# A change to a kernel

A Trainium2 kernel in raw Bass. Each change is traced through the code before it is run; then its result is given, and at the end why.

## The inputs

From the reference program:

~~~python
kernel_name = 'mk_adj_preln_d4_adj_64_ae8ba7'
~~~

The reference program's inputs, by name, type and shape:

~~~text
x: float32 [8192, 64]
adj: float32 [8192, 8192]
L0_gnn_W: float32 [2, 128, 64]
L1_gnn_t: float32 [1]
L2_gnn_W0: float32 [64, 64]
L2_gnn_b0: float32 [64]
L2_gnn_W1: float32 [64, 64]
L2_gnn_b1: float32 [64]
L2_gnn_W2: float32 [64, 64]
L2_gnn_b2: float32 [64]
L3_gnn_W: float32 [64, 64]
~~~

## The kernel

This version passes the check below. Parts that the changes do not touch are left out, as marked.

~~~python
from contextlib import ExitStack
import concourse.bass as bass
from concourse import mybir
F32 = mybir.dt.float32
I32 = mybir.dt.int32
ALU = mybir.AluOpType
ACT = mybir.ActivationFunctionType
AX = mybir.AxisListType.X
P = 128
D = 64
SW = 1024
NT = SW // P
NQ = 4
BANK = 512
NI = SW // BANK
SWEEPS = 7
EPS = 1e-5
F_CONST, B_CONST, R_CONST = 1.0, 0.1, 0.01
TINY = 1.1754944e-38
RSQRT_GUESS = float(0x5F3759DF)
TURNED = (1, 2)
BY_SQUARE = (4, 5, 6)
RING = 8
SQUARE = 32
def strip_of(k, s, T):
    return s if k in (1, 3, 5) else (T - 1) - s
def first_sweep(T, unit, post, turn):
    def block(kind, s, u, units=range(NQ)):
        for q in units:
            unit(kind, 1, s, u, q)
# ... lines 31 to 59 left out
HELD = (0, 1, 2, 3, 7)
def between(T, k, unit, post, turn):
    def some(d, units):
        for q in units:
            unit("diag", k, d, d, q)
    some(T - 3, (0,))
    post(k, T - 1)
    some(T - 3, (1, 2, 3))
    some(T - 2, (0, 1))
    some(T - 1, range(NQ))
    if k == 1:
        turn(2, 0)
    some(T - 2, (2, 3))
    post(k + 1, 0)
    some(T - 4, range(NQ))
def middle_sweep(T, k, unit, post, turn, degrees):
    for s in range(1, T):
        for u in range(s):
            for q in range(NQ):
                unit("shared", k, s, u, q)
                if s > 1 and u == 0 and q == 0:
                    post(k, s - 1)
                    if k == 2:
                        turn(2, s)
            if u == 0 and s == 1 and k == 2:
                turn(2, 1)
            if u == 0 and 3 <= s < T - 1:
                for q in range(NQ):
                    unit("diag", k, s - 3, s - 3, q)
        if k == 3 and s == 1:
            degrees()
def last_sweeps(T, unit, post):
    def block(kind, s, u, units=range(NQ)):
        for q in units:
            unit(kind, 6, s, u, q)
    block("shared", 1, 0)
    for s in range(2, T):
        block("shared", s, 0, (0,))
        post(6, s - 1)
        block("shared", s, 0, (1, 2, 3))
        for n in range(1, s):
            block("shared", s, n)
            if n == s - 1:
                block("diag", s - 2, s - 2)
            if s < T - 1 or n < s - 2:
                block("lower", n - 1, s - 1)
    block("lower", T - 4, T - 2, (0,))
    post(6, T - 1)
    block("lower", T - 4, T - 2, (1, 2, 3))
    block("lower", T - 3, T - 2)
    block("diag", T - 2, T - 2, (0, 1))
    block("lower", 0, T - 1)
    block("diag", T - 2, T - 2, (2, 3))
    for r in range(1, T - 1):
        block("lower", r, T - 1)
        post(7, r - 1)
    block("diag", T - 1, T - 1)
    post(7, T - 2)
    post(7, T - 1)
def graph_layers(nc, x, adj, wpairs, bias, eye, same, out):
    NTILES = x.shape[1]
    T = NTILES // NT
    assert adj.shape[0] == T * T * NQ and T == 8
    def strip(k, s):
        return strip_of(k, s, T)
    def nothing(*_):
        pass
    units = []
    def note(*key):
        units.append(key)
# ... lines 130 to 135 left out
    unit_no = {key: n for n, key in enumerate(units)}
    assert len(unit_no) == len(units)
    def done(key):
        return unit_no[key] + 1
    def block_done(kind, k, s, u):
        return done((kind, k, s, u, NQ - 1))
    def is_kept(key):
        return key[0] == "own" and key[2] in HELD
    loads = [key for key in units if not (key[0] == "diag" and key[1] == 1 and key[2] in HELD)]
    ring_loads = [key for key in loads if not is_kept(key)]
    ring_no = {key: n for n, key in enumerate(ring_loads)}
    kept_no = {key: n for n, key in enumerate(key for key in loads if is_kept(key))}
    def is_summed(key):
        kind, k, s, u, q = key
        return (k == 1 and (kind == "own" or kind == "shared" or (kind == "alone" and s > 0))
                or (kind, k, s) == ("shared", 2, T - 1))
    def is_squared(key):
        kind, k = key[:2]
        return (kind == "shared" and 3 <= k <= 6) or (kind == "diag" and k + 1 in BY_SQUARE)
    def only_squared(key):
        return is_squared(key) and not (key[0] == "shared" and key[1] in (3, 6))
    square_no = {key: n for n, key in enumerate(key for key in units if is_squared(key))}
    squares = list(square_no)
    eye_no = {key: n for n, key in enumerate(
        key for key in units if key[0] == "diag" and key[1] == 6)}
    folds = [key[:4] for key in units if key[4] == NQ - 1 and key[0] in ("diag", "lower")]
    fold_no = {key: n for n, key in enumerate(folds)}
    opened = [key[:4] for key in units if key[4] == 0 and key[0] in ("diag", "lower")]
    bank_of = {}
    for n, key in enumerate(opened):
        kind, k, s, u = key
# ... lines 167 to 173 left out
    for key in opened:
        before_in_bank[key] = in_bank.get(bank_of[key])
        in_bank[bank_of[key]] = key
    def kept_before(k, s):
        return (T - 1) * (k - 1) + s
    def strips_before(k, s):
        return T * (k - 1) + s
    def turns_before(k, s):
        return (T - 1) - s if k == 1 else T + s
    with ExitStack() as ctx:
        def sb(name, shape, dt=F32):
            return ctx.enter_context(nc.sbuf_tensor(name, shape, dt))
        def ps(name, shape):
            return ctx.enter_context(nc.psum_tensor(name, shape, F32))
        def sem(name):
            return ctx.enter_context(nc.semaphore(name))
        ring = sb("ring", [P, RING, 2, SW])
        extra = sb("extra", [P, NQ, 2, SW])
        vecs = sb("vecs", [P, NTILES, 2, D])
        resid = sb("resid", [P, NTILES, D])
        partial = sb("partial", [P, 2, T, BANK])
        row_sums = sb("row_sums", [P, 2, SW])
        row_fold = sb("row_fold", [P, SW])
        scratch = sb("scratch", [P, 3, BANK])
        sum_sb = sb("sum_sb", [P, BANK])
# ... lines 199 to 202 left out
        degree = sb("degree", [P, NTILES])
# ... lines 204 to 206 left out
        x_shift = dinv
# ... lines 208 to 214 left out
        ident = sb("ident", [P, P])
# ... lines 216 to 218 left out
        turn_ps = ps("turn_ps", [P, BANK])
        post_ps = ps("post_ps", [P, BANK])
        banks = [sum_ps[0][:, :], sum_ps[1][:, :], shared_ps[0][:, 0, :], shared_ps[0][:, 1, :]]
        NW = 4
        x_loaded = [sem("x_loaded_first"), sem("x_loaded_second"), sem("x_loaded_rest")]
        w_loaded = sem("w_loaded")
        ring_landed = [sem(f"ring_landed{c}") for c in range(RING)]
        extra_landed = [sem(f"extra_landed{q}") for q in range(NQ)]
        unit_done = sem("unit_done")
        squared = sem("squared")
        eye_added = sem("eye_added")
        vec_ready = sem("vec_ready")
# ... lines 231 to 235 left out
        rows_added = sem("rows_added")
        rows_folded = sem("rows_folded")
# ... lines 238 to 240 left out
        deg_copied = sem("deg_copied")
# ... lines 242 to 251 left out
        out_stored = sem("out_stored")
        def after(eng, sem, count):
            if count > 0:
                eng.wait_ge(sem, count)
        def slot_of(key):
            kind, k, s, u, q = key
            if kind == "diag" and k == 1 and s in HELD:
                key = ("own", 1, s, s, q)
            if is_kept(key):
                return extra[:, q], extra_landed[q], 16 * (kept_no[key] // NQ + 1)
            n = ring_no[key]
            return ring[:, n % RING], ring_landed[n % RING], 16 * (n // RING + 1)
        def square_slot(key):
            return extra[:, square_no[key] % NQ]
        rows_at = {}
        rows_of = [[] for _ in range(T + 1)]
        for key in units:
# ... lines 269 to 277 left out
        block = ctx.enter_context(nc.Block())
        @block.sync
        def _(sp):
            first = slice((T - 1) * NT, T * NT)
            sp.dma_start(resid[:, first, :], x[:, first, :]).then_inc(x_loaded[0], 16)
            def wait_for_slot(last):
                if is_kept(last):
                    sp.wait_ge(unit_done, done(("diag", 1, last[2], last[2], last[4])))
                elif only_squared(last):
                    sp.wait_ge(squared, square_no[last] + 1)
                else:
                    sp.wait_ge(unit_done, done(last))
                if last in rows_at:
                    sp.wait_ge(rows_added, rows_at[last])
            for key in loads:
                kind, k, s, u, q = key
                row, col = (s, u) if k == 1 else (strip(k, s), strip(k, u))
                slot, landed, _ = slot_of(key)
                if is_kept(key):
                    if kept_no[key] >= NQ:
                        wait_for_slot(list(kept_no)[kept_no[key] - NQ])
                elif ring_no[key] >= RING:
                    wait_for_slot(ring_loads[ring_no[key] - RING])
                sp.dma_start(slot.rearrange("p b i -> p (b i)"),
                             adj[(row * T + col) * NQ + q]).then_inc(landed, 16)
        @block.gpsimd
        def _(pool):
            pool.wait_ge(w_loaded, 16 * NW)
            for key in eye_no:
                q = key[4]
                slot, landed, count = slot_of(key)
                pool.wait_ge(landed, count)
                for b in range(2):
                    cols = slice((2 * q + b) * P, (2 * q + b + 1) * P)
                    nc.gpsimd.tensor_tensor(slot[:, b, cols], slot[:, b, cols], ident[:, :],
                                            ALU.add).then_inc(eye_added, 1)
        @block.scalar
        def _(act):
            for n, (lo, hi) in enumerate(((T - 2, T - 1), (0, T - 2))):
                act.dma_start(resid[:, lo * NT:hi * NT, :], x[:, lo * NT:hi * NT, :]).then_inc(
                    x_loaded[n + 1], 16)
            def load_constants():
                act.dma_start(ident[:, :], eye).then_inc(w_loaded, 16)
                act.dma_start(weights[:, :, :], wpairs).then_inc(w_loaded, 16)
                act.dma_start(same_row[:, :], same).then_inc(w_loaded, 16)
                act.dma_start(bias_sb[:, :, :], bias).then_inc(w_loaded, 16)
            def by_tile(n, func, done_sem, to, **how):
                for t in range((T - 1 - n) * NT, (T - n) * NT):
                    col = {name: v[:, t:t + 1] for name, v in how.items()}
                    last = nc.scalar.activation(to(t), resid[:, t, :], func, **col)
                last.then_inc(done_sem, 1)
            def add_up(n):
                if n < 3:
                    act.wait_ge(x_loaded[n], 16)
                by_tile(n, ACT.Copy, x_summed, lambda t: unused[:, t, :], accum_out=x_sum)
            def copy_turned(k, s):
                to = partial[:, 0, s, :] if k == 1 else turned_sb[:, :]
                act.wait_ge(turned, turns_before(k, s) + 1)
                if k == 2:
                    after(act, post_done, strips_before(k, s))
                nc.scalar.activation(to, turn_ps[:, :], ACT.Copy).then_inc(turn_copied, 1)
            add_up(1)
            for n in range(1, T):
                if n + 1 < T:
                    add_up(n + 1)
                act.wait_ge(mean_ready, n)
                by_tile(n, ACT.Square, x_squared, lambda t: unused_2[t], bias=neg_mean, accum_out=x_dev)
                act.wait_ge(scale_ready, n)
                by_tile(n, ACT.Relu, vec_ready, lambda t: vecs[:, t, 0, :], bias=x_shift,
                        scale=x_scale)
                if n == 1:
                    load_constants()
                else:
                    copy_turned(1, T + 1 - n)
            def keep(s):
                act.wait_ge(unit_done, block_done("shared", 1, s, s - 1))
                nc.scalar.activation(partial[:, 1, s, :], shared_ps[s % 2][:, 1, :],
                                     ACT.Copy).then_inc(partial_kept, 1)
            def take_sum(s):
                act.wait_ge(unit_done, block_done("own", 1, s, s))
                after(act, post_done, s)
                nc.scalar.activation(sum_sb[:, :], shared_ps[s % 2][:, 0, :],
                                     ACT.Copy).then_inc(sum_copied, 1)
            def post(k, s):
                i = strip(k, s)
                z = post_ps[:, :].rearrange("p (t d) -> p t d", d=D)
                act.wait_ge(post_done, strips_before(k, s) + 1)
                if k == 2:
                    after(act, resid_kept, s)
                for h in range(2):
                    half = slice(h * NT // 2, (h + 1) * NT // 2)
                    tiles = slice(i * NT + half.start, i * NT + half.stop)
                    if k == 1:
                        nc.scalar.activation(vecs[:, tiles, 1, :], z[:, half], ACT.Tanh).then_inc(
                            vec_ready if h else vec_begun, 1)
                    else:
                        nc.scalar.activation(new_x[:, half, :], z[:, half], ACT.Tanh).then_inc(
                            tanh_ready, 1)
            copy_turned(1, 1)
# ... lines 377 to 383 left out
                copy_turned(2, s)
                post(2, s)
            for key in squares:
                m = square_no[key]
                slot, landed, count = slot_of(key)
                act.wait_ge(landed, count)
                act.wait_ge(unit_done, done(squares[m - NQ]) if m >= NQ else
                            block_done("diag", 1, T - 1, T - 1))
                nc.scalar.activation(square_slot(key), slot, ACT.Square).then_inc(squared, 1)
            for s in range(T):
                tiles = slice(strip(7, s) * NT, (strip(7, s) + 1) * NT)
                act.wait_ge(vec_ready, strips_before(SWEEPS + 1, s) + 1)
                act.dma_start(out[:, tiles, :], resid[:, tiles, :]).then_inc(out_stored, 16)
            act.wait_ge(out_stored, 16 * T)
        @block.tensor
        def _(pe):
            waited = {}
            def upto(sem, count):
                if count > waited.get(sem.name, 0):
                    waited[sem.name] = count
                    pe.wait_ge(sem, count)
            def vectors_of(k, col, q):
                if k == 1:
                    upto(vec_ready, T - col)
                    return
                p = [strip(k - 1, s) for s in range(T)].index(col)
                if q < NQ // 2:
                    upto(vec_begun, strips_before(k - 1, p) + 1)
                else:
                    upto(vec_ready, strips_before(k, p) + 1)
            def shared(k, s, u, q):
                key = ("shared", k, s, u, q)
                col = strip(k, u)
                to = shared_ps[s % 2]
                opens, closes = (u, q) == (0, 0), (u, q) == (s - 1, NQ - 1)
                slot, landed, count = slot_of(key)
                if opens and s > 2:
                    upto(partial_kept, kept_before(k, s - 2))
                elif opens and k > 1:
                    upto(partial_kept, kept_before(k - 1, T - 2 if s == 2 else T - 1))
                    upto(folded, fold_no["diag", k - 1, T - 1, T - 1] + 1)
                if opens and k == 1:
                    upto(sum_copied, s - 1)
                elif opens and (k, s) == (2, 1):
                    upto(sum_copied, T)
                vectors_of(k, col, q)
                vectors_of(k + 1, col, q)
                if only_squared(key):
                    upto(squared, square_no[key] + 1)
                else:
                    pe.wait_ge(landed, count)
                    if is_squared(key):
                        upto(squared, square_no[key] + 1)
                direct = square_slot(key) if only_squared(key) else slot
                srcs = ((direct, square_slot(key)) if k == 3 else
                        (square_slot(key), slot) if k == 6 else (direct, direct))
                for b in range(2):
                    for g in range(2):
                        first = opens and b == 0 and not (g == 0 and k == 1 and s == 1)
                        for i in range(NI):
                            last = nc.tensor.matmul(
                                to[i * D:(i + 1) * D, g, :],
                                vecs[:, col * NT + 2 * q + b, (k - 1 + g) % 2, :],
                                srcs[g][:, b, i * BANK:(i + 1) * BANK], start=first,
                                stop=closes and b == 1 and not (g == 0 and k == 1),
                                skip_group_check=True)
                last.then_inc(unit_done, 1)
            def single(key, k, bank, col, opens, closes):
                q = key[4]
                slot, landed, count = slot_of(key)
                vectors_of(k, col, q)
                if only_squared(key):
                    upto(squared, square_no[key] + 1)
                    slot = square_slot(key)
                elif key in eye_no:
                    upto(eye_added, 2 * eye_no[key] + 2)
                elif not (key[0] == "diag" and key[1] == 1 and key[2] in HELD):
                    pe.wait_ge(landed, count)
                for b in range(2):
                    for i in range(NI):
                        last = nc.tensor.matmul(
                            bank[i * D:(i + 1) * D, :], vecs[:, col * NT + 2 * q + b, (k - 1) % 2, :],
                            slot[:, b, i * BANK:(i + 1) * BANK], start=opens and b == 0,
                            stop=closes and b == 1, skip_group_check=True)
                last.then_inc(unit_done, 1)
            at = [0]
            def unit(kind, k, s, u, q):
                key = (kind, k, s, u, q)
                assert unit_no[key] == at[0]
                at[0] += 1
                if kind == "shared":
                    shared(k, s, u, q)
                elif kind in ("alone", "own"):
                    opens = s < 2 and (u, q) == (T - 1, 0)
                    single(key, 1, shared_ps[s % 2][:, 0, :], u, opens,
                           kind == "own" and q == NQ - 1)
                else:
                    if q == 0:
                        before = before_in_bank[key[:4]]
                        if before is not None:
                            upto(folded, fold_no[before] + 1)
                        if bank_of[key[:4]] >= 2:
                            upto(partial_kept, kept_before(k, T - 2))
                            if k == 1:
                                upto(sum_copied, T - 1)
                    single(key, k + 1, banks[bank_of[key[:4]]], strip(k, u), q == 0, q == NQ - 1)
            def turn(k, s):
                i = strip(k, s)
                n = turns_before(k, s)
                if n == 0:
                    pe.wait_ge(w_loaded, 16 * NW)
                vectors_of(k, i, 0)
                vectors_of(k, i, NQ - 1)
                upto(turn_copied, n)
                for t in range(NT // 2):
                    for c in range(2):
                        last = nc.tensor.matmul(
                            turn_ps[c * D:(c + 1) * D, t * P:(t + 1) * P],
                            vecs[:, i * NT + c * NT // 2 + t, (k - 1) % 2, :], ident[:, :],
                            start=True, stop=True)
                last.then_inc(turned, 1)
            def degrees():
                pe.wait_ge(rows_parted, T + 2)
                upto(turn_copied, 2 * T)
                nc.tensor.matmul(turn_ps[:, 0:T * SW // SQUARE], same_row[:, :],
                                 row_parts[:, 0:T, :].rearrange("p s c -> p (s c)"),
                                 start=True, stop=True).then_inc(deg_done, 1)
            def post(k, s):
                i = strip(k, s)
                src = sum_sb[:, :]
                if k == 1:
                    upto(sum_copied, s + 1)
                elif k == 7 or s == 0:
                    src = partial[:, (k - 1) % 2, i, :]
                    upto(folded, 1 + max(fold_no[key] for key in folds
                                         if key[1] == k - 1 and strip(k - 1, key[2]) == i))
                else:
                    upto(sum_ready, kept_before(k, s) - (T - 1))
                if k in TURNED:
                    upto(turn_copied, turns_before(k, s) + 1)
                upto(vec_ready, T + strips_before(k, s))
                terms = [(src, weights[:, k - 1, :])]
                if k in TURNED:
                    turned_rows = partial[:, 0, s, :] if k == 1 else turned_sb[:, :]
                    terms.append((turned_rows, weights[:, SWEEPS + k - 1, :]))
                to = post_ps[:, :].rearrange("p (c t d) -> p t c d", c=2, d=D)
                for t in range(NT // 2):
                    for n, (rows, w) in enumerate(terms):
                        last = nc.tensor.matmul(to[:, t], rows[:, t * P:(t + 1) * P], w,
                                                start=n == 0, stop=n == len(terms) - 1,
                                                skip_group_check=True)
                last.then_inc(post_done, 1)
            first_sweep(T, unit, post, turn)
            between(T, 1, unit, post, turn)
# ... lines 538 to 542 left out
        def _(dve):
            n_steps = [0]
            def then(ins):
                n_steps[0] += 1
                ins.then_inc(step, 1)
                dve.wait_ge(step, n_steps[0])
            def spread(col, n=NT):
                return col.rearrange("p (t o) -> p t o", o=1).broadcast_to([P, n, D])
# ... lines 551 to 582 left out
            KEPT = {2: 0, 3: T, 6: 2 * T}
            def post(k, s):
                i = strip(k, s)
                strip_tiles = slice(i * NT, (i + 1) * NT)
                x_strip = resid[:, strip_tiles, :]
                z = post_ps[:, :].rearrange("p (t d) -> p t d", d=D)
                if k != 2:
                    dve.wait_ge(post_done, strips_before(k, s) + 1)
                dve.wait_ge(vec_ready, strips_before(k + 1, s))
                if k in KEPT:
                    after(dve, resid_kept, KEPT[k] + s)
                if k == 7:
                    if s == 0:
                        dve.wait_ge(resid_kept, 3 * T)
                    then(nc.vector.tensor_tensor(cen[:, :, :], z, spread(dinv[:, strip_tiles]),
                                                 ALU.mult))
                    nc.vector.tensor_tensor(x_strip, x_strip, cen[:, :, :],
                                            ALU.add).then_inc(vec_ready, 1)
                elif s == T - 1:
                    update(k, s, slice(0, NT), z, (vec_begun, vec_ready))
                else:
                    update(k, s, slice(0, NT // 2), z, (vec_begun,))
                    update(k, s, slice(NT // 2, NT), z, (vec_ready,))
                if k in KEPT:
                    nc.vector.tensor_copy(x_strip, new_x[:, :, :]).then_inc(resid_kept, 1)
            def update(k, s, half, z, dones):
                n = half.stop - half.start
                first = strip(k, s) * NT
                tiles = slice(first + half.start, first + half.stop)
                x_i, h_i = resid[:, tiles, :], vecs[:, tiles, 0, :]
                m = n // len(dones)
                v_next = [vecs[:, first + half.start + c * m:first + half.start + (c + 1) * m,
                               k % 2, :] for c in range(len(dones))]
                new, c1, c2 = new_x[:, half, :], cen[:, half, :], cen2[:, half, :]
                z_all, z = z, z[:, half]
                if k == 2:
                    dve.wait_ge(tanh_ready, 2 * s + half.stop // (NT // 2))
                    then(nc.vector.tensor_tensor(new, new, x_i, ALU.add))
                    norm(new, v_next, half, dones)
# ... lines 622 to 641 left out
            def fold(kind, k, s, u):
# ... lines 643 to 648 left out
                if (kind, s) == ("diag", 0):
                    nc.vector.tensor_copy(to, bank).then_inc(folded, 1)
                    return
                dve.wait_ge(partial_kept, kept_before(k, s))
                nc.vector.tensor_tensor(to, bank, to, ALU.add).then_inc(folded, 1)
            def take_sum(k, s):
                i = strip(k, s)
                dve.wait_ge(unit_done, block_done("shared", k, s, s - 1))
                dve.wait_ge(post_done, strips_before(k, s))
                dve.wait_ge(folded, fold_no["diag", k - 1, T - 1 - s, T - 1 - s] + 1)
                nc.vector.tensor_tensor(sum_sb[:, :], shared_ps[s % 2][:, 0, :],
                                        partial[:, (k - 1) % 2, i, :], ALU.add).then_inc(sum_ready, 1)
            def keep(k, s):
                nc.vector.tensor_copy(partial[:, k % 2, strip(k, s), :],
                                      shared_ps[s % 2][:, 1, :]).then_inc(partial_kept, 1)
            def add_rows(key):
                of_strip = rows_of[key[2] if key[1] == 1 else T]
                n = of_strip.index(key)
                if n == 0:
                    return
                slot, landed, count = slot_of(key)
                dve.wait_ge(landed, count)
                after(dve, rows_added, rows_at[key] - 1)
                first = row_sums[:, :, :]
                if n == 1:
                    first, landed, count = slot_of(of_strip[0])
                    dve.wait_ge(landed, count)
                    after(dve, rows_folded, (key[2] if key[1] == 1 else T))
                nc.vector.tensor_tensor(row_sums[:, :, :], first, slot, ALU.add).then_inc(
                    rows_added, 1)
            def fold_rows(s):
# ... lines 680 to 689 left out
                if s == T:
                    dve.wait_ge(rows_parted, T + 1)
                    nc.vector.tensor_tensor(row_parts[:, 0, :], row_parts[:, 0, :],
                                            row_parts[:, T, :], ALU.add).then_inc(rows_parted, 1)
            def copy_degrees():
                dve.wait_ge(deg_done, 1)
                squares_of = turn_ps[:, 0:T * SW // SQUARE].rearrange("p (t a) -> p t a", a=P // SQUARE)
                for a in range(P // SQUARE):
                    rows = slice(a * SQUARE, (a + 1) * SQUARE)
                    nc.vector.tensor_copy(degree[rows, :], squares_of[rows, :, a]).then_inc(
                        deg_copied, 1)
            def inverse_roots():
                deg, floor, y, t = (dtmp[:, c, :] for c in range(4))
                dve.wait_ge(deg_copied, P // SQUARE)
                then(nc.vector.tensor_scalar(deg, degree[:, :], 1.0, None, ALU.add))
                then(nc.vector.tensor_scalar(floor, deg, TINY, None, ALU.max))
                rsqrt(y, floor, t)
                then(nc.vector.scalar_tensor_tensor(out=dinv[:, :], in0=deg, scalar=0.0, in1=y,
                                                    op0=ALU.is_gt, op1=ALU.mult))
            def first_norm():
                tiles = slice((T - 1) * NT, T * NT)
                dve.wait_ge(x_loaded[0], 16)
                norm(resid[:, tiles, :], [vecs[:, tiles, 0, :]], slice(0, NT), (vec_ready,))
            def mean(n):
                tiles = slice((T - 1 - n) * NT, (T - n) * NT)
                dve.wait_ge(x_summed, n)
                nc.vector.tensor_scalar(neg_mean[:, tiles], x_sum[:, tiles], -1.0 / D, None,
                                        ALU.mult).then_inc(mean_ready, 1)
# ... lines 718 to 795 left out
def kernel(x, adj, L0_gnn_W, L1_gnn_t, L2_gnn_W0, L2_gnn_b0, L2_gnn_W1, L2_gnn_b1, L2_gnn_W2,
# ... lines 797 to 801 left out
    n = x.shape[0]
    t = n // SW
    a = {}
    a["x_rows"] = np.ascontiguousarray(np.asarray(x).reshape(n // P, P, D).transpose(1, 0, 2))
    a["adj_units"] = np.ascontiguousarray(
        np.asarray(adj).reshape(t, SW, t, NQ, 2, P).transpose(0, 2, 3, 5, 4, 1)).reshape(
            t * t * NQ, P, 2 * SW)
    w0 = np.asarray(L0_gnn_W)
    eye = np.eye(P, dtype=np.float32)
# ... lines 811 to 817 left out
        np.stack([np.asarray(b) for b in (L2_gnn_b0, L2_gnn_b1, L2_gnn_b2)]), (P, 3, D)))
    a["eye"] = eye
    a["same_rows"] = np.tile(eye[:SQUARE, :SQUARE], (P // SQUARE, P // SQUARE))
    nc = bacc.Bacc("TRN2", target_bir_lowering=False, num_devices=1)
    aps = [nc.dram_tensor(name, v.shape, mb.dt.float32, kind="ExternalInput").ap()
           for name, v in a.items()]
    out = nc.dram_tensor("out_rows", a["x_rows"].shape, mb.dt.float32, kind="ExternalOutput").ap()
    graph_layers(nc, *aps, out)
    r = run_bass_kernel_spmd(nc, [a], core_ids=[0])
    rows = r.results[0]["out_rows"]
    return np.ascontiguousarray(rows.transpose(1, 0, 2)).reshape(n, D)
~~~

## The check

Each version is built for the chip and then run in the instruction-level simulator with its race detector on. The run must end, and the outputs must be finite and agree with the reference within bounds. A version can fail by a data race, a semaphore race, a deadlock, NaN or inf, wrong values, a read of memory that it has not written, or a refusal by the build. The simulator fills memory that was never written with NaN and refuses most reads of bytes that still belong to an earlier tile.

## Change 1, to the kernel above

~~~diff
--- before.py
+++ after.py
@@ -20,7 +20,8 @@
 RSQRT_GUESS = float(0x5F3759DF)
 TURNED = (1, 2)
 BY_SQUARE = (4, 5, 6)
-RING = 8
+SLOTS = 13
+TWICE = (3, 6)
 SQUARE = 32
 def strip_of(k, s, T):
     return s if k in (1, 3, 5) else (T - 1) - s
@@ -63,6 +64,8 @@
         for q in units:
             unit("diag", k, d, d, q)
     some(T - 3, (0,))
+    if k in TWICE:
+        unit("again", k, T - 1, T - 2, NQ - 1)
     post(k, T - 1)
     some(T - 3, (1, 2, 3))
     some(T - 2, (0, 1))
@@ -72,11 +75,22 @@
     some(T - 2, (2, 3))
     post(k + 1, 0)
     some(T - 4, range(NQ))
+def twice(unit, k, s, u, q):
+    unit("shared", k, s, u, q)
+    if q > 0:
+        unit("again", k, s, u, q - 1)
+    elif u > 0:
+        unit("again", k, s, u - 1, NQ - 1)
+    elif s > 1:
+        unit("again", k, s - 1, s - 2, NQ - 1)
 def middle_sweep(T, k, unit, post, turn, degrees):
     for s in range(1, T):
         for u in range(s):
             for q in range(NQ):
-                unit("shared", k, s, u, q)
+                if k in TWICE:
+                    twice(unit, k, s, u, q)
+                else:
+                    unit("shared", k, s, u, q)
                 if s > 1 and u == 0 and q == 0:
                     post(k, s - 1)
                     if k == 2:
@@ -91,12 +105,15 @@
 def last_sweeps(T, unit, post):
     def block(kind, s, u, units=range(NQ)):
         for q in units:
-            unit(kind, 6, s, u, q)
+            if kind == "shared":
+                twice(unit, 6, s, u, q)
+            else:
+                unit(kind, 6, s, u, q)
     block("shared", 1, 0)
     for s in range(2, T):
-        block("shared", s, 0, (0,))
+        block("shared", s, 0, (0, 1))
         post(6, s - 1)
-        block("shared", s, 0, (1, 2, 3))
+        block("shared", s, 0, (2, 3))
         for n in range(1, s):
             block("shared", s, n)
             if n == s - 1:
@@ -104,8 +121,10 @@
             if s < T - 1 or n < s - 2:
                 block("lower", n - 1, s - 1)
     block("lower", T - 4, T - 2, (0,))
+    unit("again", 6, T - 1, T - 2, NQ - 1)
+    block("lower", T - 4, T - 2, (1,))
     post(6, T - 1)
-    block("lower", T - 4, T - 2, (1, 2, 3))
+    block("lower", T - 4, T - 2, (2, 3))
     block("lower", T - 3, T - 2)
     block("diag", T - 2, T - 2, (0, 1))
     block("lower", 0, T - 1)
@@ -139,25 +158,36 @@
         return unit_no[key] + 1
     def block_done(kind, k, s, u):
         return done((kind, k, s, u, NQ - 1))
-    def is_kept(key):
-        return key[0] == "own" and key[2] in HELD
-    loads = [key for key in units if not (key[0] == "diag" and key[1] == 1 and key[2] in HELD)]
-    ring_loads = [key for key in loads if not is_kept(key)]
-    ring_no = {key: n for n, key in enumerate(ring_loads)}
-    kept_no = {key: n for n, key in enumerate(key for key in loads if is_kept(key))}
     def is_summed(key):
         kind, k, s, u, q = key
         return (k == 1 and (kind == "own" or kind == "shared" or (kind == "alone" and s > 0))
                 or (kind, k, s) == ("shared", 2, T - 1))
     def is_squared(key):
         kind, k = key[:2]
-        return (kind == "shared" and 3 <= k <= 6) or (kind == "diag" and k + 1 in BY_SQUARE)
-    def only_squared(key):
-        return is_squared(key) and not (key[0] == "shared" and key[1] in (3, 6))
-    square_no = {key: n for n, key in enumerate(key for key in units if is_squared(key))}
-    squares = list(square_no)
+        return kind == "again" or (kind, k) in (("shared", 4), ("shared", 5)) or (
+            kind == "diag" and k + 1 in BY_SQUARE)
+    squares = [key for key in units if is_squared(key)]
+    square_no = {key: n for n, key in enumerate(squares)}
     eye_no = {key: n for n, key in enumerate(
         key for key in units if key[0] == "diag" and key[1] == 6)}
+    def load_of(key):
+        kind, k, s, u, q = key
+        if kind == "again":
+            return ("shared", k, s, u, q)
+        if kind == "diag" and k == 1 and s in HELD:
+            return ("own", 1, s, s, q)
+        return key
+    loads = [key for key in units if load_of(key) == key]
+    last_use = {load_of(key): key for key in units}
+    ROWS = SLOTS - 1
+    free_at = [-SLOTS + n for n in range(SLOTS - 1)] + [done(("diag", 2, T - 4, T - 4, NQ - 1))]
+    slot_no, landing, had_slot, loads_in = {}, {}, {}, [[] for _ in range(SLOTS)]
+    for key in loads:
+        slot_no[key] = c = free_at.index(min(free_at))
+        free_at[c] = done(last_use[key])
+        had_slot[key] = loads_in[c][-1] if loads_in[c] else None
+        loads_in[c].append(key)
+        landing[key] = 16 * len(loads_in[c])
     folds = [key[:4] for key in units if key[4] == NQ - 1 and key[0] in ("diag", "lower")]
     fold_no = {key: n for n, key in enumerate(folds)}
     opened = [key[:4] for key in units if key[4] == 0 and key[0] in ("diag", "lower")]
@@ -174,6 +204,13 @@
     for key in opened:
         before_in_bank[key] = in_bank.get(bank_of[key])
         in_bank[bank_of[key]] = key
+    def roles(kind, k):
+        if k not in TWICE:
+            return (0, 1)
+        return (0,) if (kind == "shared") == (k == 3) else (1,)
+    def role_done(k, g, s):
+        return max(block_done(kind, k, s, s - 1) for kind in ("shared", "again")
+                   if (kind, k, s, s - 1, 0) in unit_no and g in roles(kind, k))
     def kept_before(k, s):
         return (T - 1) * (k - 1) + s
     def strips_before(k, s):
@@ -187,12 +224,11 @@
             return ctx.enter_context(nc.psum_tensor(name, shape, F32))
         def sem(name):
             return ctx.enter_context(nc.semaphore(name))
-        ring = sb("ring", [P, RING, 2, SW])
-        extra = sb("extra", [P, NQ, 2, SW])
+        slots = sb("slots", [P, SLOTS, 2, SW])
         vecs = sb("vecs", [P, NTILES, 2, D])
         resid = sb("resid", [P, NTILES, D])
         partial = sb("partial", [P, 2, T, BANK])
-        row_sums = sb("row_sums", [P, 2, SW])
+        row_sums = slots[:, ROWS]
         row_fold = sb("row_fold", [P, SW])
         scratch = sb("scratch", [P, 3, BANK])
         sum_sb = sb("sum_sb", [P, BANK])
@@ -219,11 +255,11 @@
         turn_ps = ps("turn_ps", [P, BANK])
         post_ps = ps("post_ps", [P, BANK])
         banks = [sum_ps[0][:, :], sum_ps[1][:, :], shared_ps[0][:, 0, :], shared_ps[0][:, 1, :]]
-        NW = 4
+        NW = 3
         x_loaded = [sem("x_loaded_first"), sem("x_loaded_second"), sem("x_loaded_rest")]
+        eye_loaded = sem("eye_loaded")
         w_loaded = sem("w_loaded")
-        ring_landed = [sem(f"ring_landed{c}") for c in range(RING)]
-        extra_landed = [sem(f"extra_landed{q}") for q in range(NQ)]
+        slot_landed = [sem(f"slot_landed{c}") for c in range(SLOTS)]
         unit_done = sem("unit_done")
         squared = sem("squared")
         eye_added = sem("eye_added")
@@ -254,15 +290,9 @@
             if count > 0:
                 eng.wait_ge(sem, count)
         def slot_of(key):
-            kind, k, s, u, q = key
-            if kind == "diag" and k == 1 and s in HELD:
-                key = ("own", 1, s, s, q)
-            if is_kept(key):
-                return extra[:, q], extra_landed[q], 16 * (kept_no[key] // NQ + 1)
-            n = ring_no[key]
-            return ring[:, n % RING], ring_landed[n % RING], 16 * (n // RING + 1)
-        def square_slot(key):
-            return extra[:, square_no[key] % NQ]
+            key = load_of(key)
+            c = slot_no[key]
+            return slots[:, c], slot_landed[c], landing[key]
         rows_at = {}
         rows_of = [[] for _ in range(T + 1)]
         for key in units:
@@ -280,29 +310,22 @@
         def _(sp):
             first = slice((T - 1) * NT, T * NT)
             sp.dma_start(resid[:, first, :], x[:, first, :]).then_inc(x_loaded[0], 16)
-            def wait_for_slot(last):
-                if is_kept(last):
-                    sp.wait_ge(unit_done, done(("diag", 1, last[2], last[2], last[4])))
-                elif only_squared(last):
-                    sp.wait_ge(squared, square_no[last] + 1)
-                else:
-                    sp.wait_ge(unit_done, done(last))
-                if last in rows_at:
-                    sp.wait_ge(rows_added, rows_at[last])
             for key in loads:
                 kind, k, s, u, q = key
                 row, col = (s, u) if k == 1 else (strip(k, s), strip(k, u))
                 slot, landed, _ = slot_of(key)
-                if is_kept(key):
-                    if kept_no[key] >= NQ:
-                        wait_for_slot(list(kept_no)[kept_no[key] - NQ])
-                elif ring_no[key] >= RING:
-                    wait_for_slot(ring_loads[ring_no[key] - RING])
+                before = had_slot[key]
+                if before is not None:
+                    sp.wait_ge(unit_done, done(last_use[before]))
+                    if before in rows_at:
+                        sp.wait_ge(rows_added, rows_at[before])
+                elif slot_no[key] == ROWS:
+                    sp.wait_ge(rows_folded, T + 1)
                 sp.dma_start(slot.rearrange("p b i -> p (b i)"),
                              adj[(row * T + col) * NQ + q]).then_inc(landed, 16)
         @block.gpsimd
         def _(pool):
-            pool.wait_ge(w_loaded, 16 * NW)
+            pool.wait_ge(eye_loaded, 16)
             for key in eye_no:
                 q = key[4]
                 slot, landed, count = slot_of(key)
@@ -316,8 +339,8 @@
             for n, (lo, hi) in enumerate(((T - 2, T - 1), (0, T - 2))):
                 act.dma_start(resid[:, lo * NT:hi * NT, :], x[:, lo * NT:hi * NT, :]).then_inc(
                     x_loaded[n + 1], 16)
+            act.dma_start(ident[:, :], eye).then_inc(eye_loaded, 16)
             def load_constants():
-                act.dma_start(ident[:, :], eye).then_inc(w_loaded, 16)
                 act.dma_start(weights[:, :, :], wpairs).then_inc(w_loaded, 16)
                 act.dma_start(same_row[:, :], same).then_inc(w_loaded, 16)
                 act.dma_start(bias_sb[:, :, :], bias).then_inc(w_loaded, 16)
@@ -384,12 +407,12 @@
                 copy_turned(2, s)
                 post(2, s)
             for key in squares:
-                m = square_no[key]
                 slot, landed, count = slot_of(key)
-                act.wait_ge(landed, count)
-                act.wait_ge(unit_done, done(squares[m - NQ]) if m >= NQ else
-                            block_done("diag", 1, T - 1, T - 1))
-                nc.scalar.activation(square_slot(key), slot, ACT.Square).then_inc(squared, 1)
+                if key[0] == "again":
+                    act.wait_ge(unit_done, done(load_of(key)))
+                else:
+                    act.wait_ge(landed, count)
+                nc.scalar.activation(slot, slot, ACT.Square).then_inc(squared, 1)
             for s in range(T):
                 tiles = slice(strip(7, s) * NT, (strip(7, s) + 1) * NT)
                 act.wait_ge(vec_ready, strips_before(SWEEPS + 1, s) + 1)
@@ -411,8 +434,8 @@
                     upto(vec_begun, strips_before(k - 1, p) + 1)
                 else:
                     upto(vec_ready, strips_before(k, p) + 1)
-            def shared(k, s, u, q):
-                key = ("shared", k, s, u, q)
+            def shared(kind, k, s, u, q):
+                key = (kind, k, s, u, q)
                 col = strip(k, u)
                 to = shared_ps[s % 2]
                 opens, closes = (u, q) == (0, 0), (u, q) == (s - 1, NQ - 1)
@@ -426,25 +449,20 @@
                     upto(sum_copied, s - 1)
                 elif opens and (k, s) == (2, 1):
                     upto(sum_copied, T)
-                vectors_of(k, col, q)
-                vectors_of(k + 1, col, q)
-                if only_squared(key):
+                for g in roles(kind, k):
+                    vectors_of(k + g, col, q)
+                if is_squared(key):
                     upto(squared, square_no[key] + 1)
                 else:
                     pe.wait_ge(landed, count)
-                    if is_squared(key):
-                        upto(squared, square_no[key] + 1)
-                direct = square_slot(key) if only_squared(key) else slot
-                srcs = ((direct, square_slot(key)) if k == 3 else
-                        (square_slot(key), slot) if k == 6 else (direct, direct))
                 for b in range(2):
-                    for g in range(2):
+                    for g in roles(kind, k):
                         first = opens and b == 0 and not (g == 0 and k == 1 and s == 1)
                         for i in range(NI):
                             last = nc.tensor.matmul(
                                 to[i * D:(i + 1) * D, g, :],
                                 vecs[:, col * NT + 2 * q + b, (k - 1 + g) % 2, :],
-                                srcs[g][:, b, i * BANK:(i + 1) * BANK], start=first,
+                                slot[:, b, i * BANK:(i + 1) * BANK], start=first,
                                 stop=closes and b == 1 and not (g == 0 and k == 1),
                                 skip_group_check=True)
                 last.then_inc(unit_done, 1)
@@ -452,12 +470,11 @@
                 q = key[4]
                 slot, landed, count = slot_of(key)
                 vectors_of(k, col, q)
-                if only_squared(key):
+                if is_squared(key):
                     upto(squared, square_no[key] + 1)
-                    slot = square_slot(key)
                 elif key in eye_no:
                     upto(eye_added, 2 * eye_no[key] + 2)
-                elif not (key[0] == "diag" and key[1] == 1 and key[2] in HELD):
+                elif load_of(key) == key:
                     pe.wait_ge(landed, count)
                 for b in range(2):
                     for i in range(NI):
@@ -471,8 +488,8 @@
                 key = (kind, k, s, u, q)
                 assert unit_no[key] == at[0]
                 at[0] += 1
-                if kind == "shared":
-                    shared(k, s, u, q)
+                if kind in ("shared", "again"):
+                    shared(kind, k, s, u, q)
                 elif kind in ("alone", "own"):
                     opens = s < 2 and (u, q) == (T - 1, 0)
                     single(key, 1, shared_ps[s % 2][:, 0, :], u, opens,
@@ -491,16 +508,14 @@
                 i = strip(k, s)
                 n = turns_before(k, s)
                 if n == 0:
-                    pe.wait_ge(w_loaded, 16 * NW)
+                    pe.wait_ge(eye_loaded, 16)
                 vectors_of(k, i, 0)
                 vectors_of(k, i, NQ - 1)
                 upto(turn_copied, n)
+                strip_vecs = vecs[:, i * NT:(i + 1) * NT].rearrange("p (c t) g d -> p t g c d", c=2)
                 for t in range(NT // 2):
-                    for c in range(2):
-                        last = nc.tensor.matmul(
-                            turn_ps[c * D:(c + 1) * D, t * P:(t + 1) * P],
-                            vecs[:, i * NT + c * NT // 2 + t, (k - 1) % 2, :], ident[:, :],
-                            start=True, stop=True)
+                    last = nc.tensor.transpose(turn_ps[:, t * P:(t + 1) * P],
+                                               strip_vecs[:, t, (k - 1) % 2], ident[:, :])
                 last.then_inc(turned, 1)
             def degrees():
                 pe.wait_ge(rows_parted, T + 2)
@@ -528,6 +543,9 @@
                     terms.append((turned_rows, weights[:, SWEEPS + k - 1, :]))
                 to = post_ps[:, :].rearrange("p (c t d) -> p t c d", c=2, d=D)
                 for t in range(NT // 2):
+                    if k == 3:
+                        last = nc.tensor.transpose(to[:, t], src[:, t * P:(t + 1) * P], ident[:, :])
+                        continue
                     for n, (rows, w) in enumerate(terms):
                         last = nc.tensor.matmul(to[:, t], rows[:, t * P:(t + 1) * P], w,
                                                 start=n == 0, stop=n == len(terms) - 1,
@@ -653,12 +671,13 @@
                 nc.vector.tensor_tensor(to, bank, to, ALU.add).then_inc(folded, 1)
             def take_sum(k, s):
                 i = strip(k, s)
-                dve.wait_ge(unit_done, block_done("shared", k, s, s - 1))
+                dve.wait_ge(unit_done, role_done(k, 0, s))
                 dve.wait_ge(post_done, strips_before(k, s))
                 dve.wait_ge(folded, fold_no["diag", k - 1, T - 1 - s, T - 1 - s] + 1)
                 nc.vector.tensor_tensor(sum_sb[:, :], shared_ps[s % 2][:, 0, :],
                                         partial[:, (k - 1) % 2, i, :], ALU.add).then_inc(sum_ready, 1)
             def keep(k, s):
+                dve.wait_ge(unit_done, role_done(k, 1, s))
                 nc.vector.tensor_copy(partial[:, k % 2, strip(k, s), :],
                                       shared_ps[s % 2][:, 1, :]).then_inc(partial_kept, 1)
             def add_rows(key):
~~~

### Trace

**Step 1, the diff in order.**
- Constants: `RING` goes; `SLOTS = 13` and `TWICE = (3, 6)` come.
- `between`, `twice`, `middle_sweep`, `last_sweeps`: each k=3 or k=6 shared unit gets a lagging "again" unit.
- Load bookkeeping: `load_of`, `last_use`, `free_at`, `had_slot`, `landing`. Then `roles` and `role_done`.
- SBUF: `ring`, `extra` and `row_sums` become `slots`, with `row_sums = slots[:, 12]`.
- Semaphores: `NW` 4 to 3, new `eye_loaded`, `slot_landed[13]`.
- SP: new reuse waits. Pool: waits `eye_loaded`. ACT: eye DMA moved up, squares in place.
- PE: `shared` by role, `single`, `turn` through `transpose` with a changed wait, `post` with a transpose for k=3.
- DVE: `take_sum` and `keep` wait on `role_done`.

**Step 2, space.** Before: 8 + 4 slots of 8 KiB plus 8 KiB of `row_sums`, 104 KiB. After: 13 × 8 = 104 KiB. No growth.

**Step 3, unit order.** Is each "again" listed once, after its shared unit? For k=3: shared(1,0,0); shared(1,0,1), again(1,0,0); and so on. Shared(2,0,0) is followed by again(1,0,3). The last, again(3,7,6,3), comes from `between`. For k=6, again(6,s-1,s-2,3) falls after shared(6,s,0,0), before `post(6, s - 1)`; again(6,7,6,3) comes before `post(6, T - 1)`. Each occurs once, and layer 6's sum is complete before its post.

**Step 4, roles.** k=3: shared gives (0,), raw data for layer 3; again gives (1,), squared for layer 4. k=6: shared gives (1,), raw for layer 7; again gives (0,), squared for layer 6. This equals the old `srcs` table.

**Step 5, in-place squares.** Can ACT square a slot while PE reads it raw? For "again", `act.wait_ge(unit_done, done(load_of(key)))` puts it after the raw matmuls, and PE had waited `landed`. Other squared keys wait for their landing and have no raw reader. PE waits `squared` before reading. No hazard remains here.

**Step 6, slot reuse.** SP waits `done(last_use[before])` and `rows_added` where rows are summed. Squares and eye additions precede that last use through PE's own waits. Held "own" blocks keep a slot until their diag unit, since `load_of` maps that diag onto them; the old four-slot store shows that at most four such loads overlap, so other slots stay available. Each slot's next increment follows its last consumer, so the landing counts stay ordered.

**Step 7, slot 12.** It is reserved until the unit diag(2,4,4,3). After that, 11 loads take older slots, the next wins the tie on lower index, and about the 13th, shared(3,3,0,0), takes slot 12. SP first waits `rows_folded >= 9`. PE's `degrees()` sits after s=1 of k=3 and already requires the final row fold through `rows_parted`, so the wait closes no cycle in the printed code. The inside of `fold_rows` is left out.

**Step 8, PSUM.** Roles 0 and 1 are separate 2 KiB banks. For k=3, `take_sum` may read bank 0 while again(3,s,s-1,3) writes bank 1; the skill's PSUM page confines collisions to one bank and quadrant. `keep` now waits for `role_done(k, 1, s)`. Reopening a pair at s+2 waits `partial_kept` for s, which DVE raises after its `take_sum` there, and PE has also waited `sum_ready` in `post`.

**Step 9, DVE and PE around the last again.** lower(6,4,6,0) runs before again(6,7,6,3). A cycle would need its bank's predecessor to be folded by DVE after `take_sum(6, 7)`. Bank assignment and the DVE driver are left out, so this is not decided.

**Step 10, transposes.** In `turn` the input is [128, 2, 64], whose columns run c then d; output row c·64+d equals the old placement. The target is fp32 PSUM from fp32 input, a legal form. Whether the builder accepts the three-dimensional operand is not shown. For k=3 the weight is dropped, which equals the old product only if that pair matrix is the identity; the lines that build it are left out.

**Step 11, constants.** Three DMAs now raise `w_loaded` to 48, and `NW = 3` matches. Who waits for it? The old lines in print were `pool.wait_ge(w_loaded, 16 * NW)` and, in `turn`, `pe.wait_ge(w_loaded, 16 * NW)`. That PE wait covered `ident`, and also `weights` for all later posts and `same_row` for `degrees`. Both lines now name `eye_loaded`, which counts only the DMA into `ident`.

**Step 12, does another line order `weights`?** `post(1, 0)` on PE waits `sum_copied >= 1`, `turn_copied` and `vec_ready >= 8`, then multiplies by `weights[:, 0, :]` and `weights[:, 7, :]`. ACT raises `sum_copied` and `turn_copied` after issuing `act.dma_start(weights[:, :, :], wpairs)`, but issue is not completion. The skill's DMA page says the data has landed only once the completion semaphore has its full count. The seven later `vec_ready` counts also come from ACT without a printed wait on `w_loaded`. The PE code up to the first post is printed apart from the order of calls in `first_sweep`, and has no such wait. `degrees` waits `rows_parted` and `turn_copied`, so on the printed lines `same_row` looks open too. For `weights`, a left-out DVE or ACT wait could only help if it sat ahead of these early increments; none is visible.

**Step 13, `ident` itself.** Pool waits `eye_loaded` before its additions, and PE's first turn waits for it before any transpose, the k=3 post included. That part is ordered.

**Step 14, weighing.** The slots, squares and banks close on printed waits. The finding is the unordered pair in Step 12: the DMA write of `weights` against PE's read in the first post. In time the DMA probably lands long before, so NaN is less likely than a report from the race detector. Lesser risks are a builder refusal of the reshaped transpose operand and the unseen bank order. The forecast is a data race on `weights`.

Verdict before the run: it fails with a data race (chance of passing: 8 in 100).

### Result

The version was refused by the build.

~~~text
AssertionError: matmul: the stationary operand (lhsT) lowers to [[8192, 128], [512, 2], [1, 64]], which must be a [K, M] pattern with exactly one free dimension (got 3 dims including the partition dim); slice or rearrange lhsT so its free dims merge (the compiler back end: "RHS AP can only have one free dimension")
  line 421, in graph_layers: @block.tensor
  line 554, in _: first_sweep(T, unit, post, turn)
  line 34, in first_sweep: turn(1, j)
  line 517, in turn: last = nc.tensor.transpose(turn_ps[:, t * P:(t + 1) * P],
~~~

## Trying a fix

The build refuses the stationary operand of the transpose in `turn`, a question Step 10 left open. A row of `vecs` holds 64 × 2 × 64 = 8192 elements, and one tile 128. The changed `rearrange` pairs tiles t and t + 4, so `[512, 2]` is the c step of 4 × 128, and `[1, 64]` is d. A merge would need a c step of 64, so each half must be a separate stationary operand, transposed into its own 64 PSUM partitions; another `vecs` layout would reach far more lines. The k == 3 transpose takes a plain slice of `src` and lacks this slip. Step 12's gap is mended too: `eye_loaded` replaced the wait that covered `weights` and `same_row`, so PE's `post` must wait for `w_loaded`.

~~~diff
--- before.py
+++ after.py
@@ -513,8 +513,9 @@
                 vectors_of(k, i, NQ - 1)
                 upto(turn_copied, n)
-                strip_vecs = vecs[:, i * NT:(i + 1) * NT].rearrange("p (c t) g d -> p t g c d", c=2)
                 for t in range(NT // 2):
-                    last = nc.tensor.transpose(turn_ps[:, t * P:(t + 1) * P],
-                                               strip_vecs[:, t, (k - 1) % 2], ident[:, :])
+                    for c in range(2):
+                        last = nc.tensor.transpose(
+                            turn_ps[c * D:(c + 1) * D, t * P:(t + 1) * P],
+                            vecs[:, i * NT + c * NT // 2 + t, (k - 1) % 2, :], ident[:, :])
                 last.then_inc(turned, 1)
             def degrees():
@@ -527,4 +528,5 @@
                 i = strip(k, s)
                 src = sum_sb[:, :]
+                upto(w_loaded, 16 * NW)
                 if k == 1:
                     upto(sum_copied, s + 1)
~~~

Each stationary operand is now `[[8192, 128], [1, 64]]`, with the placement of the old matmuls. The new wait asks for 48, exactly what three DMAs supply, and ACT issues them without needing a post, so it closes no cycle; the first post precedes `degrees`, which covers `same_row`. What remains is the k == 3 transpose into a split PSUM view, which the build had not reached, and the unseen DVE order of Step 9. These leave real doubt, though passing is likelier. Chance of passing: 66 in 100.

The patched version was refused by the build.

~~~text
DOES NOT COMPILE: (Matmult: I-4050)Source Kernel "kernel:"File "kernel.py",line 517 [INTERNAL_ERROR] [NCC_IBIR151] PSUM partition on transpose matrix multiplication outputs must be 0, got partition 64 instead!
[cut]
~~~

### A second try, on top of the first

The first try cured the operand's shape, since the build now goes past that assertion, but its patch fell short by keeping `transpose`. NCC_IBIR151 wants a transpose's PSUM output to start at partition 0 and got 64. With c = 1 the output is `turn_ps[64:128, ...]`, because `c * D` = 64; with c = 0 it starts at 0. The two messages together rule out `transpose` for this turn: both halves cannot be one operand, as their step is 512 rather than 64, and the second half may not be transposed into partition 64. A plain matmul against `ident` gives the same rows and was accepted there before the change, so only this instruction goes back. The k == 3 transpose in `post` fills `to[:, t]` from partition 0 and stays. The rest of the message is cut.

~~~diff
--- before.py
+++ after.py
@@ -515,7 +515,8 @@
                 for t in range(NT // 2):
                     for c in range(2):
-                        last = nc.tensor.transpose(
+                        last = nc.tensor.matmul(
                             turn_ps[c * D:(c + 1) * D, t * P:(t + 1) * P],
-                            vecs[:, i * NT + c * NT // 2 + t, (k - 1) % 2, :], ident[:, :])
+                            vecs[:, i * NT + c * NT // 2 + t, (k - 1) % 2, :], ident[:, :],
+                            start=True, stop=True)
                 last.then_inc(turned, 1)
             def degrees():
~~~

These matmuls are those of the version that passed, so neither refusal can return from `turn`; `eye_loaded` still orders `ident`, and the `w_loaded` wait still orders the weights. The slots, the lagging units and the k == 3 transpose remain from the change. That transpose starts at partition 0, but its split output view may still be refused, and the simulator has yet to run the slot reuse and the hidden fold order of Step 9. Passing is likelier than not. Chance of passing: 72 in 100.

The patched version passed the check.

The run confirms that the plain matmuls build and that the rest of change 1 agrees with the reference; it was not on a chip. The patch cures the fault but gives up the transpose in `turn`. The runs do not "rule out `transpose` for this turn": with this layout of `vecs` they rule out one transpose of both halves, and one into partition 64. No message refuses the half at partition 0. No run tested `upto(w_loaded, 16 * NW)` alone. The first try's claim that `post` must have this wait rests on the printed lines: a left-out ACT or DVE line may already order `weights`, and `NW = 3` has no printed reader left after change 1.

## Why change 1 failed

Two build rules matter, both known from the messages. The first refused change 1: the stationary operand may have one free dim, so an outer step must equal the inner run for a merge. The second refused only the first try: an fp32 transpose's PSUM output must start at partition 0, which the plain fp32 matmul's here need not. Before the change, one matmul per `c` met both, with a contiguous slice of one tile as operand and no transpose in play.

On a chip. The build refuses this version, so no program exists and nothing reaches a chip.

The trace in hindsight. Step 10 fell short. It reached the right operand, gave its shape as [128, 2, 64], called the transpose "a legal form" on dtype and memory alone, and left builder acceptance open. Step 14 then ranked that refusal among "lesser risks". The operand's element steps were never worked out, though they show that the dims cannot merge. The replaced code gave a hint, since it issued one matmul per `c`. A build refusal also comes before any race the simulator could report, so it had to be weighed first.

The race of Steps 11 and 12 is sound on the printed lines: `post(1, 0)` reads `weights` with no visible wait on `w_loaded`. The refused version never ran, so no run showed it. If no left-out line orders it, the patched version closes it with `upto(w_loaded, 16 * NW)` in PE's `post`, ahead of `degrees`, so `same_row` is covered as well. The concern of Step 9 did not come about: the patched version keeps that unit order and ran to its end. The three-dimensional output of the k=3 transpose was accepted.

To carry over. When the stationary operand of a matmul or a transpose changes, write out its [step, count] pairs and check that its free dims merge into one. For a transpose, check also that the PSUM output starts at partition 0. Do so before weighing any runtime fault.
